# A change to a kernel

A Trainium2 kernel in Tile for eight cores. Each change is traced through the code before it is run; then its result is given, and at the end why.

## The inputs

The reference program's inputs, by name, type and shape, before any split over the cores:

~~~text
x: bfloat16 [64, 32, 256]
ctx_512: bfloat16 [64, 257, 128]
L0_xattn_Wq: bfloat16 [256, 1024]
L0_xattn_Wk: bfloat16 [128, 1024]
L0_xattn_Wv: bfloat16 [128, 1024]
L0_xattn_Wo: bfloat16 [1024, 256]
L0_xattn_bo: bfloat16 [256]
L0_attn_Wq: bfloat16 [256, 256]
L0_attn_bq: bfloat16 [256]
L0_attn_Wk: bfloat16 [256, 256]
L0_attn_bk: bfloat16 [256]
L0_attn_Wv: bfloat16 [256, 256]
L0_attn_bv: bfloat16 [256]
L0_attn_Wo: bfloat16 [256, 256]
L0_attn_bo: bfloat16 [256]
L0_attn_nrope_freq: bfloat16 [1]
L0_ffn_Wr: bfloat16 [8, 256]
L0_ffn_br: bfloat16 [8]
L0_ffn_Wl1: bfloat16 [8, 256, 1024]
L0_ffn_bl1: bfloat16 [8, 1024]
L0_ffn_Wl2: bfloat16 [8, 512, 256]
L0_ffn_bl2: bfloat16 [8, 256]
L0_ffn_biases_N: bfloat16 [8]
~~~

## The kernel

This version passes the check below.

~~~python
import math
import concourse.bass as bass
from concourse import mybir
F32 = mybir.dt.float32
BF16 = mybir.dt.bfloat16
U32 = mybir.dt.uint32
I32 = mybir.dt.int32
AF = mybir.ActivationFunctionType
OP = mybir.AluOpType
AX = mybir.AxisListType
NB = 8
NQ = 32
NK = 257
KT = [(0, 86), (86, 86), (172, 85)]
H = 16
NE = 8
def input_shard_spec():
    s8 = ("core_a", "core_b", "hbm")
    return {"x": (s8, None, None), "ctx_512": (s8, None, None)}
def kernel(tc, ins, outs):
    nc = tc.nc
    x_d, ctx_d = ins["x"], ins["ctx_512"]
    out_d = outs[0]
    P = 128
    import contextlib
    with contextlib.ExitStack() as es:
        wp = es.enter_context(tc.tile_pool(name="wp", bufs=1))
        wk = es.enter_context(tc.tile_pool(name="wk", bufs=2))
        ps = es.enter_context(tc.tile_pool(name="ps", bufs=1, space=bass.MemoryType.PSUM))
        def psS(shape, dt=F32, name="psS"):
            return ps.tile(shape, dt, tag="S", bufs=3, name=name)
        def psT(shape, dt=F32, name="psT"):
            return ps.tile(shape, dt, tag="T", bufs=2, name=name)
        def psO(shape, dt=F32, name="psO"):
            return ps.tile(shape, dt, tag="O", bufs=1, name=name)
        def psM(shape, dt=F32, name="psM", c=0):
            return ps.tile(shape, dt, tag=f"M{c}", bufs=1, name=name)
        frq = wp.tile([P, 1], BF16, name="frq")
        x_sb = wp.tile([P, 2, 256], BF16, name="x_sb")
        wk_sb = wp.tile([P, 1024], BF16, name="wk_sb")
        wq_sb = wp.tile([P, 2, 1024], BF16, name="wq_sb")
        ctx_sb = wp.tile([P, NB, 3, 128], BF16, name="ctx_sb")
        ctx_tail = wp.tile([8, 128], BF16, name="ctx_tail")
        ctxT = wp.tile([P, 1, NB * NK], BF16, name="ctxT")
        ctx_rows = ctx_d[:, :, :].rearrange("b k c -> (b k) c")
        wv_sb = wp.tile([P, 1024], BF16, name="wv_sb")
        wo_sb = wp.tile([P, 8, 256], BF16, name="wo_sb")
        w2_sb = wp.tile([P, 2, 768], BF16, name="w2_sb")
        wo2_sb = wp.tile([P, 2, 256], BF16, name="wo2_sb")
        def load_ctx(eng, kt, hf):
            k0, kn = KT[kt]
            eng.dma_start(out=ctx_sb[:kn, 4 * hf:4 * hf + 4, kt, :], in_=ctx_d[4 * hf:4 * hf + 4, k0:k0 + kn, :].rearrange("b p c -> p b c"))
        brow = wp.tile([1, 256 + 768 + 256], BF16, name="brow")
        rrow = wp.tile([1, 2, 2 * NE], BF16, name="rrow")
        nc.vector.memset(rrow[:], 0.0)
        wr_sb = wp.tile([NE, 256], BF16, name="wr_sb")
        bl1_sb = wp.tile([64, 128], BF16, name="bl1_sb")
        bl2_sb = wp.tile([NE, 256], BF16, name="bl2_sb")
        nc.sync.dma_start(out=x_sb[:], in_=x_d[:, :, :].rearrange("b q d -> (b q) d").rearrange("(h p) d -> p h d", p=P))
        nc.scalar.dma_start(out=frq[:], in_=ins["L0_attn_nrope_freq"][:].unsqueeze(0).to_broadcast([P, 1]))
        nc.sync.dma_start(out=wq_sb[:], in_=ins["L0_xattn_Wq"].rearrange("(k p) n -> p k n", p=P))
        nc.scalar.dma_start(out=wk_sb[:], in_=ins["L0_xattn_Wk"][:, :])
        nc.scalar.dma_start(out=bl1_sb[:], in_=ins["L0_ffn_bl1"].rearrange("e (k p) -> (e k) p", p=P))
        nc.scalar.dma_start(out=wr_sb[:], in_=ins["L0_ffn_Wr"][:, :])
        nc.sync.dma_start_transpose(out=ctxT[:, :, 0:2048], in_=ctx_rows[0:2048, :])
        for kt in range(3):
            load_ctx(nc.sync, kt, 0)
        nc.sync.dma_start(out=ctx_tail[:], in_=ctx_rows[2048:2056, :])
        for kt in range(3):
            load_ctx(nc.sync, kt, 1)
        nc.sync.dma_start(out=wv_sb[:], in_=ins["L0_xattn_Wv"][:, :])
        nc.sync.dma_start(out=wo_sb[:], in_=ins["L0_xattn_Wo"].rearrange("(k p) n -> p k n", p=P))
        nc.sync.dma_start(out=brow[:, 0:256], in_=ins["L0_xattn_bo"][:].unsqueeze(0))
        for i, n in enumerate(["Wq", "Wk", "Wv"]):
            nc.sync.dma_start(out=w2_sb[:, :, i * 256:(i + 1) * 256], in_=ins["L0_attn_" + n].rearrange("(k p) n -> p k n", p=P))
        for off, n in [(256, "L0_attn_bq"), (512, "L0_attn_bk"), (768, "L0_attn_bv"), (1024, "L0_attn_bo")]:
            nc.sync.dma_start(out=brow[:, off:off + 256], in_=ins[n][:].unsqueeze(0))
        nc.sync.dma_start(out=wo2_sb[:], in_=ins["L0_attn_Wo"].rearrange("(k p) n -> p k n", p=P))
        nc.sync.dma_start(out=rrow[:, 1, NE:2 * NE], in_=ins["L0_ffn_biases_N"][:].unsqueeze(0))
        for a in range(2):
            nc.sync.dma_start(out=rrow[:, 0, a * NE:(a + 1) * NE], in_=ins["L0_ffn_br"][:].unsqueeze(0))
        nc.sync.dma_start(out=bl2_sb[:], in_=ins["L0_ffn_bl2"][:, :])
        wl1_sb, wl2_sb = [], []
        for e in range(NE):
            a = wp.tile([P, 2, 1024], BF16, name=f"wl1_{e}")
            nc.sync.dma_start(out=a[:], in_=ins["L0_ffn_Wl1"][e].rearrange("(k p) n -> p k n", p=P))
            wl1_sb.append(a)
            b = wp.tile([P, 4, 256], BF16, name=f"wl2_{e}")
            nc.sync.dma_start(out=b[:], in_=ins["L0_ffn_Wl2"][e].rearrange("(k p) n -> p k n", p=P))
            wl2_sb.append(b)
        nc.scalar.preload_act_table_set("silu_and_others")
        def make_ident(t, n):
            nc.gpsimd.memset(t, 0.0)
            nc.gpsimd.affine_select(out=t, in_=t, compare_op=OP.not_equal, fill=1.0, base=0, pattern=[[-1, n]], channel_multiplier=1)
        warm = wp.tile([P, 512], BF16, name="warm")
        nc.vector.memset(warm[:], 0.0)
        idb = wp.tile([P, P], BF16, name="idb")
        make_ident(idb[:], P)
        mhalf = wp.tile([P, 2], F32, name="mhalf")
        nc.gpsimd.memset(mhalf[:], -0.5)
        iota_p = wp.tile([P, 1], I32, name="iota_p")
        nc.gpsimd.iota(iota_p[:], pattern=[[0, 1]], base=0, channel_multiplier=1)
        io8i = wp.tile([P, 16], I32, name="io8i")
        nc.gpsimd.iota(io8i[:], pattern=[[1, 16]], base=0, channel_multiplier=0)
        ones_r = wp.tile([1, P], BF16, name="ones_r")
        nc.gpsimd.memset(ones_r[:], 1.0)
        idf = wp.tile([P, P], F32, name="idf")
        make_ident(idf[:], P)
        Pts = []
        for i in range(3):
            t = wp.tile([P, 4, NK + 1], BF16, name=f"Pt{i}")
            nc.gpsimd.memset(t[:, :, NK:NK + 1], 0.0)
            Pts.append(t)
        def layernorm(src, out_ap, tagp):
            st = wk.tile([P, 6], F32, tag=tagp + "st", name="st")
            nc.vector.bn_stats(out=st[:], in_=src)
            mv = wk.tile([P, 2], F32, tag=tagp + "mv", name="mv")
            nc.vector.bn_aggr(out=mv[:], in_=st[:])
            ve = wk.tile([P, 1], F32, tag=tagp + "ve", name="ve")
            nc.gpsimd.tensor_scalar(out=ve[:], in0=mv[:, 1:2], scalar1=1e-5, scalar2=None, op0=OP.add)
            rs = wk.tile([P, 1], F32, tag=tagp + "rs", name="rs")
            nc.gpsimd.tensor_tensor(out=rs[:], in0=ve[:], in1=mhalf[:, 0:1], op=OP.pow)
            yield
            nc.vector.tensor_scalar(out=out_ap, in0=src, scalar1=mv[:, 0:1], scalar2=rs[:, 0:1], op0=OP.subtract, op1=OP.mult)
        def mm(out, lhsT, rhs, start=True, stop=True):
            nc.tensor.matmul(out, lhsT, rhs, start=start, stop=stop)
        ENG = mybir.EngineType
        xn1T = wp.tile([P, 2, 2, P], BF16, name="xn1T")
        wkT = wp.tile([P, 8, P], BF16, name="wkT")
        qT = wp.tile([P, 2, 8, P], BF16, name="qT")
        QT = wp.tile([P, NB, H, NQ], BF16, name="QT")
        mv1 = wp.tile([P, 2, 2], F32, name="mv1")
        ve1 = wp.tile([P, 2], F32, name="ve1")
        rs1 = wp.tile([P, 2], F32, name="rs1")
        pos_i = wp.tile([P, 1], I32, name="pos_i")
        io16 = wp.tile([P, 16], F32, name="io16")
        nexp = wp.tile([P, 4], F32, name="nexp")
        rpw = wp.tile([P, 4], F32, name="rpw")
        for j in range(4):
            nc.gpsimd.memset(nexp[:, j:j + 1], -(1 << j) / 16.0)
        base_t = wp.tile([P, 1], F32, name="base_t")
        base_b = wp.tile([P, 4], F32, name="base_b")
        ang = wp.tile([P, 16], F32, name="ang")
        acs = wp.tile([P, 16], F32, name="acs")
        sn = wp.tile([P, 16], F32, name="sn")
        cs = wp.tile([P, 16], F32, name="cs")
        ropeC = wp.tile([P, 2, 16], F32, name="ropeC")
        ropeS = wp.tile([P, 2, 16], F32, name="ropeS")
        mask4f = wp.tile([P, 4], F32, name="mask4f")
        mask4 = wp.tile([P, 4, NQ], BF16, name="mask4")
        def ctx_tail_tr():
            pt = psM([P, 8], BF16, name="ctxps")
            nc.tensor.transpose(pt[:], ctx_tail[:], idb[:8, :8])
            nc.vector.tensor_copy(out=ctxT[:, 0, 2048:2056], in_=pt[:])
        def xn_tr(hf):
            xn = wk.tile([P, 256], BF16, tag="xn1", name="xn1")
            nc.vector.tensor_scalar(out=xn[:], in0=x_sb[:, hf, :], scalar1=mv1[:, hf, 0:1], scalar2=rs1[:, hf:hf + 1], op0=OP.subtract, op1=OP.mult)
            pt = psM([P, 2, P], BF16, name="xn1ps")
            for k in range(2):
                nc.tensor.transpose(pt[:, k, :], xn[:, k * P:(k + 1) * P], idb[:])
            nc.vector.tensor_copy(out=xn1T[:, :, hf, :], in_=pt[:])
        def q_proj(hf, g):
            pq = psS([P, 4, P], name="pq")
            for i in range(4):
                for k in range(2):
                    mm(pq[:, i, :], wq_sb[:, k, (4 * g + i) * P:(4 * g + i + 1) * P], xn1T[:, k, hf, :], k == 0, k == 1)
            (nc.scalar.copy if g == 0 else nc.vector.tensor_copy)(out=qT[:, hf, 4 * g:4 * g + 4, :], in_=pq[:])
        def qk_proj(hf, g, par):
            pq = psS([P, 4, P], name="pq2")
            for i in range(4):
                mm(pq[:, i, :], wkT[par * 64:(par + 1) * 64, 4 * g + i, :], qT[par * 64:(par + 1) * 64, hf, 4 * g + i, :])
            dst = QT[:, 4 * hf:4 * hf + 4].rearrange("p b (k two) q -> p two k b q", two=2)[:, par, 4 * g:4 * g + 4]
            src = pq[:].rearrange("p i (b q) -> p i b q", q=NQ)
            if (g == 0) if hf == 0 else (par == 0):
                nc.scalar.mul(out=dst, in_=src, mul=0.125)
            else:
                nc.vector.tensor_scalar(out=dst, in0=src, scalar1=0.125, scalar2=None, op0=OP.mult)
        def startup():
            wps = psM([P, 512], name="wps")
            for i in range(8):
                mm(wps[:], warm[:, 0:P], warm[:])
            V = nc.vector
            V.tensor_scalar(out=pos_i[:], in0=iota_p[:], scalar1=31, scalar2=None, op0=OP.bitwise_and)
            V.tensor_scalar(out=ang[:, 0:1], in0=pos_i[:], scalar1=2.0 * math.pi / 31.0, scalar2=None, op0=OP.mult)
            nc.scalar.activation(out=base_t[:], in_=frq[:], func=AF.Tanh, scale=0.5)
            for hf in range(2):
                st = wk.tile([P, 6], F32, tag="st1", name="st1")
                V.bn_stats(out=st[:], in_=x_sb[:, hf, :])
                V.bn_aggr(out=mv1[:, hf, :], in_=st[:])
            V.tensor_scalar(out=ve1[:], in0=mv1[:, :, 1], scalar1=1e-5, scalar2=None, op0=OP.add)
            V.tensor_scalar(out=base_b[:], in0=base_t[:].to_broadcast([P, 4]), scalar1=1700.0, scalar2=10000.0, op0=OP.mult, op1=OP.add)
            nc.gpsimd.tensor_tensor(out=rs1[:], in0=ve1[:], in1=mhalf[:], op=OP.pow)
            nc.gpsimd.tensor_tensor(out=rpw[:], in0=base_b[:], in1=nexp[:], op=OP.pow)
            xn_tr(0)
            pt = psT([P, 8, P], BF16, name="wkps")
            for k in range(8):
                nc.tensor.transpose(pt[:, k, :], wk_sb[:, k * P:(k + 1) * P], idb[:])
            def grow(j):
                n = 1 << j
                V.tensor_scalar(out=ang[:, n:2 * n], in0=ang[:, 0:n], scalar1=rpw[:, j:j + 1], scalar2=None, op0=OP.mult)
            PI_ = 3.1415925
            grow(0)
            grow(1)
            q_proj(0, 0)
            V.tensor_copy(out=wkT[:], in_=pt[:])
            grow(2)
            grow(3)
            q_proj(0, 1)
            V.tensor_scalar(out=ang[:], in0=ang[:], scalar1=-math.pi, scalar2=PI_, op0=OP.add, op1=OP.min)
            V.tensor_scalar(out=ang[:], in0=ang[:], scalar1=-PI_, scalar2=None, op0=OP.max)
            V.scalar_tensor_tensor(out=acs[:], in0=ang[:], scalar=-1.0, in1=ang[:], op0=OP.mult, op1=OP.min)
            V.tensor_scalar(out=acs[:], in0=acs[:], scalar1=math.pi / 2, scalar2=None, op0=OP.add)
            qk_proj(0, 0, 0)
            qk_proj(0, 0, 1)
            nc.scalar.activation(out=sn[:], in_=ang[:], func=AF.Sin)
            nc.scalar.activation(out=cs[:], in_=acs[:], func=AF.Sin)
            nc.scalar.preload_act_table_set("exp_and_others")
            qk_proj(0, 1, 0)
            qk_proj(0, 1, 1)
        def late_consts():
            nc.vector.tensor_copy(out=io16[:], in_=io8i[:])
            for i in range(2):
                nc.vector.tensor_scalar(out=ropeC[:, i, :], in0=cs[:], scalar1=-1.0, scalar2=None, op0=OP.mult)
            nc.vector.tensor_copy(out=ropeS[:, 0, :], in_=sn[:])
            nc.vector.tensor_scalar(out=ropeS[:, 1, :], in0=sn[:], scalar1=-1.0, scalar2=None, op0=OP.mult)
            nc.vector.tensor_reduce(out=mask4f[:], in_=idf[:].rearrange("p (b k) -> p b k", k=32), axis=AX.X, op=OP.add)
            nc.gpsimd.tensor_copy(out=mask4[:], in_=mask4f[:].unsqueeze(2).to_broadcast([P, 4, NQ]))
        x3all = wp.tile([P, 2, 8, 256], BF16, name="x3all")
        wrT = wp.tile([P, 2, 2, NE], BF16, name="wrT")
        bl1T = wp.tile([P, 64], F32, name="bl1T")
        def prep_router():
            pt = psM([P, 2, NE], BF16, name="wrps")
            for k in range(2):
                nc.tensor.transpose(pt[:, k, :], wr_sb[:, k * P:(k + 1) * P], idb[:NE, :NE])
            nc.vector.tensor_copy(out=wrT[:], in_=pt[:].unsqueeze(2).to_broadcast([P, 2, 2, NE]))
            pt = psM([P, 64], BF16, name="blps")
            nc.tensor.transpose(pt[:], bl1_sb[:], idb[:64, :64])
            nc.vector.tensor_copy(out=bl1T[:], in_=pt[:])
        ao = [wp.tile([P, 8, P], BF16, name=f"ao{hf}") for hf in range(2)]
        st = {}
        last_exp, pe_exp, last_ot, last_ao = [None], [None], [None], [None]
        def stB(b, t):
            hf, bb = divmod(b, 4)
            Pt = Pts[b % 3]
            if t == 0:
                st[b] = (wk.tile([P, 4], F32, tag="nm", bufs=3, name="nm"), wk.tile([P, 4], F32, tag="sm", bufs=3, name="sm"), wk.tile([P, 4], F32, tag="rc", bufs=3, name="rc"))
            nm, sm, rc = st[b]
            s = psS([P, NK], name="s")
            mm(s[:], QT[:, b, 4 * t:4 * t + 4, :].rearrange("p h q -> p (h q)"), ctxT[:, 0, b * NK:(b + 1) * NK])
            nc.vector.tensor_reduce(out=nm[:, t:t + 1], in_=s[:], axis=AX.X, op=OP.max, negate=True)
            last_exp[0] = nc.scalar.activation(out=Pt[:, t, 0:NK], in_=s[:], func=AF.Exp, bias=nm[:, t:t + 1], accum_out=sm[:, t:t + 1])
        def stN(b, u, eng=None):
            Pt = Pts[b % 3]
            nm, sm, rc = st[b]
            t = 2 * u
            nc.vector.reciprocal(out=rc[:, t:t + 2], in_=sm[:, t:t + 2])
            if eng is None:
                nc.gpsimd.tensor_tensor(out=Pt[:, t:t + 2, 0:NK], in0=Pt[:, t:t + 2, 0:NK], in1=rc[:, t:t + 2].unsqueeze(2).to_broadcast([P, 2, NK]), op=OP.mult)
            else:
                for w in range(t, t + 2):
                    nc.vector.tensor_scalar(out=Pt[:, w, 0:NK], in0=Pt[:, w, 0:NK], scalar1=rc[:, w:w + 1], scalar2=None, op0=OP.mult)
        def stC(b, u):
            Pt = Pts[b % 3]
            if u == 0:
                st[b, "PT"] = wk.tile([P, 3, 512], BF16, tag="PT", bufs=2, name="PT")
            pt = psT([86, 3, 256], BF16, name="ptps")
            for t in range(2):
                for kt in range(3):
                    nc.tensor.transpose(pt[:, kt, t * P:(t + 1) * P], Pt[:, 2 * u + t, kt * 86:(kt + 1) * 86], idb[:])
            nc.vector.tensor_copy(out=st[b, "PT"][:86, :, u * 256:(u + 1) * 256], in_=pt[:])
        def stO(b):
            PT = st[b, "PT"]
            o = psO([P, H, NQ], name="o")
            for kt, (k0, kn) in enumerate(KT):
                mm(o[:].rearrange("p h q -> p (h q)"), ctx_sb[:kn, b, kt, :], PT[:kn, kt, :], kt == 0, kt == 2)
            OT = wk.tile([P, H, NQ], BF16, tag="OT", bufs=2, name="OT")
            last_ot[0] = nc.scalar.copy(out=OT[:], in_=o[:])
            st[b, "OT"] = OT
        def stD(b):
            hf, bb = divmod(b, 4)
            OT = st[b, "OT"]
            pv = psO([P, 8, NQ], name="pv")
            for par in range(2):
                for i in range(8):
                    h = 2 * i + par
                    mm(pv[par * 64:(par + 1) * 64, i, :], wv_sb[:, h * 64:(h + 1) * 64], OT[:, h, :])
            last_ao[0] = nc.scalar.copy(out=ao[hf][:, :, bb * NQ:(bb + 1) * NQ], in_=pv[:])
        def xattn_gen():
            for i in range(10):
                c = i - 1
                d = i - 2
                if i < 8:
                    stB(i, 0)
                if 0 <= c < 8:
                    stN(c, 1, 1 if c == 7 else None)
                if i < 8:
                    stB(i, 1)
                yield
                if d >= 0:
                    stO(d)
                    yield
                if i < 8:
                    stB(i, 2)
                if 0 <= c < 8:
                    stC(c, 0)
                    yield
                if i < 8:
                    stB(i, 3)
                    stN(i, 0)
                yield
                if d >= 0:
                    stD(d)
                    if d == 3:
                        yield "D3"
                if 0 <= c < 8:
                    stC(c, 1)
                yield
            yield "D7"
        def xproj(hf):
            px = psM([P, 256], name="px", c=hf)
            for k in range(8):
                mm(px[:], ao[hf][:, k, :], wo_sb[:, k, :], k == 0, False)
            mm(px[:], ones_r[:], brow[:, 0:256], False, True)
            x1 = wk.tile([P, 256], F32, tag="x1", name="x1")
            nc.vector.tensor_tensor(out=x1[:], in0=px[:], in1=x_sb[:, hf, :], op=OP.add)
            return x1
        def selfattn(hf, x1):
            xn = wk.tile([P, 256], BF16, tag="xn2", name="xn2")
            yield from layernorm(x1[:], xn[:], "l2")
            yield
            pt = psM([P, 2, P], BF16, name="xn2ps", c=hf)
            for k in range(2):
                nc.tensor.transpose(pt[:, k, :], xn[:, k * P:(k + 1) * P], idb[:])
            xT = wk.tile([P, 2, P], BF16, tag="xn2T", name="xn2T")
            nc.scalar.copy(out=xT[:], in_=pt[:])
            yield
            pqk = psM([P, 8, 64], name="pqk", c=hf)
            pqkf = pqk[:].rearrange("p h d -> p (h d)")
            for k in range(2):
                mm(pqkf, xT[:, k, :], w2_sb[:, k, 0:512], k == 0, False)
            mm(pqkf, ones_r[:], brow[:, 256:768], False, True)
            pv = psM([P, 256], name="pv2", c=hf)
            for k in range(2):
                mm(pv[:], xT[:, k, :], w2_sb[:, k, 512:768], k == 0, False)
            mm(pv[:], ones_r[:], brow[:, 768:1024], False, True)
            v = wk.tile([P, 256], BF16, tag="v", name="v")
            nc.scalar.copy(out=v[:], in_=pv[:])
            qk = wk.tile([P, 8, 64], BF16, tag="qk", name="qk")
            nc.scalar.copy(out=qk[:, :, 0:32], in_=pqk[:, :, 0:32])
            t1 = wk.tile([P, 8, 2, 16], F32, tag="t1", name="t1")
            t2 = wk.tile([P, 8, 2, 16], F32, tag="t2", name="t2")
            sp = pqk[:, :, 32:64].rearrange("p h (t j) -> p h t j", t=2)
            nc.vector.tensor_tensor(out=t1[:], in0=sp, in1=ropeC[:].unsqueeze(1).to_broadcast([P, 8, 2, 16]), op=OP.mult)
            nc.vector.tensor_tensor(out=t2[:], in0=sp[:, :, ::-1, :], in1=ropeS[:].unsqueeze(1).to_broadcast([P, 8, 2, 16]), op=OP.mult)
            nc.vector.tensor_tensor(out=qk[:, :, 32:64].rearrange("p h (t j) -> p h t j", t=2), in0=t1[:], in1=t2[:], op=OP.add)
            yield
            pt = psM([64, 8, P], BF16, name="qkps", c=hf)
            for h in range(8):
                nc.tensor.transpose(pt[:, h, :], qk[:, h, :], idb[:])
            qkT = wk.tile([64, 8, P], BF16, tag="qkT", name="qkT")
            nc.vector.tensor_copy(out=qkT[:], in_=pt[:])
            yield
            sc = psM([P, 4, NQ], name="sc", c=hf)
            for b in range(4):
                for h in range(4):
                    mm(sc[b * 32:(b + 1) * 32, h, :], qkT[:, h, b * 32:(b + 1) * 32], qkT[:, 4 + h, b * 32:(b + 1) * 32])
            mx = wk.tile([P, 4], F32, tag="mx", name="mx")
            nc.vector.tensor_reduce(out=mx[:], in_=sc[:], axis=AX.X, op=OP.max)
            sd = wk.tile([P, 4, NQ], F32, tag="sd", name="sd")
            nc.vector.tensor_tensor(out=sd[:], in0=sc[:], in1=mx[:].unsqueeze(2).to_broadcast([P, 4, NQ]), op=OP.subtract)
            yield
            pe = wk.tile([P, 4, NQ], F32, tag="pe", name="pe")
            if hf == 0:
                pe_exp[0] = nc.scalar.activation(out=pe[:], in_=sd[:], func=AF.Exp, scale=0.125)
            else:
                tt = wk.tile([P, 4, NQ], F32, tag="tt", name="tt")
                nc.scalar.activation(out=tt[:], in_=sd[:], func=AF.Tanh, scale=0.0625)
                dn = wk.tile([P, 4, NQ], F32, tag="dn", name="dn")
                nc.vector.tensor_scalar(out=dn[:], in0=tt[:], scalar1=-1.0, scalar2=1.0, op0=OP.mult, op1=OP.add)
                nc.vector.reciprocal(out=dn[:], in_=dn[:])
                nc.vector.scalar_tensor_tensor(out=pe[:], in0=tt[:], scalar=1.0, in1=dn[:], op0=OP.add, op1=OP.mult)
            yield
            sm = wk.tile([P, 4], F32, tag="sm2", name="sm2")
            nc.vector.tensor_reduce(out=sm[:], in_=pe[:], axis=AX.X, op=OP.add)
            nc.vector.reciprocal(out=sm[:], in_=sm[:])
            at = wk.tile([P, 4, NQ], BF16, tag="at", name="at")
            nc.vector.tensor_tensor(out=at[:], in0=pe[:], in1=sm[:].unsqueeze(2).to_broadcast([P, 4, NQ]), op=OP.mult)
            aT = wk.tile([P, 4, NQ], BF16, tag="aT", name="aT")
            nc.vector.transpose(out=aT[:].rearrange("p h q -> p (h q)"), in_=at[:].rearrange("p h q -> p (h q)"))
            bd = wk.tile([P, 4, 4, NQ], BF16, tag="bd", name="bd")
            nc.vector.tensor_tensor(out=bd[:], in0=aT[:].unsqueeze(2).to_broadcast([P, 4, 4, NQ]), in1=mask4[:].unsqueeze(1).to_broadcast([P, 4, 4, NQ]), op=OP.mult)
            yield
            po = psM([P, 2, P], name="po", c=hf)
            for h in range(4):
                mm(po[(h % 2) * 64:(h % 2) * 64 + 64, h // 2, :], v[:, h * 64:(h + 1) * 64], bd[:, h].rearrange("p b q -> p (b q)"))
            ao = wk.tile([P, 2, P], BF16, tag="ao2", name="ao2")
            nc.scalar.copy(out=ao[:], in_=po[:])
            yield
            px = psS([P, 256], name="px2") if hf == 0 else psM([P, 256], name="px2", c=0)
            mm(px[:], ones_r[:], brow[:, 1024:1280], True, False)
            for k in range(2):
                mm(px[:], ao[:, k, :], wo2_sb[:, k, :], False, k == 1)
            x2 = wk.tile([P, 256], F32, tag="x2", name="x2")
            nc.vector.tensor_tensor(out=x2[:], in0=px[:], in1=x1[:], op=OP.add)
            return x2
        def router(hf, x2):
            xn = wk.tile([P, 256], F32, tag="xn3", name="xn3")
            yield from layernorm(x2[:], xn[:], "l3")
            yield
            pt = psM([P, 2, P], F32, name="xn3ps", c=hf)
            for k in range(2):
                nc.tensor.transpose(pt[:, k, :], xn[:, k * P:(k + 1) * P], idf[:])
            xTb = wk.tile([P, 2, P], BF16, tag="xn3Tb", name="xn3Tb")
            nc.scalar.copy(out=xTb[:], in_=pt[:])
            xTl = wk.tile([P, 2, P], BF16, tag="xn3Tl", name="xn3Tl")
            nc.vector.tensor_tensor(out=xTl[:], in0=pt[:], in1=xTb[:], op=OP.subtract)
            yield
            pr = psM([P, 2, NE], F32, name="prt", c=hf)
            prf = pr[:].rearrange("p a e -> p (a e)")
            mm(prf, ones_r[:], rrow[:, 0], True, False)
            mm(prf, ones_r[:], rrow[:, 1], False, False)
            for k in range(2):
                mm(prf, xTb[:, k, :], wrT[:, k].rearrange("p a e -> p (a e)"), False, False)
            for k in range(2):
                mm(prf, xTl[:, k, :], wrT[:, k].rearrange("p a e -> p (a e)"), False, k == 1)
            yield
            t8 = wk.tile([P, 8], F32, tag="t8", name="t8")
            nc.vector.max(out=t8[:], in_=pr[:, 1])
            i8 = wk.tile([P, 8], U32, tag="i8", name="i8")
            nc.vector.max_index(out=i8[:], in_max=t8[:], in_values=pr[:, 1])
            if8 = wk.tile([P, 8], F32, tag="if8", name="if8")
            nc.vector.tensor_copy(out=if8[:], in_=i8[:])
            m2 = wk.tile([P, NE], F32, tag="m2", name="m2")
            nc.vector.tensor_scalar(out=m2[:], in0=io16[:, 0:8], scalar1=if8[:, 1:2], scalar2=None, op0=OP.is_equal)
            df = wk.tile([P, NE], F32, tag="df", name="df")
            nc.vector.scalar_tensor_tensor(out=df[:], in0=io16[:, 0:8], scalar=if8[:, 0:1], in1=m2[:], op0=OP.is_equal, op1=OP.subtract)
            dsx = wk.tile([P, NE], F32, tag="dsx", name="dsx")
            ds = wk.tile([P, 1], F32, tag="ds", name="ds")
            nc.vector.scalar_tensor_tensor(out=dsx[:], in0=df[:], scalar=1.0, in1=pr[:, 0], op0=OP.mult, op1=OP.mult, accum_out=ds[:])
            yield
            th = wk.tile([P, 1], F32, tag="th", name="th")
            nc.scalar.activation(out=th[:], in_=ds[:], func=AF.Tanh, scale=0.5)
            yield
            sm = wk.tile([P, NE], F32, tag="sm3", name="sm3")
            nc.vector.scalar_tensor_tensor(out=sm[:], in0=m2[:], scalar=2.0, in1=df[:], op0=OP.mult, op1=OP.add)
            ew = wk.tile([P, NE], BF16, tag="ew", name="ew")
            nc.vector.scalar_tensor_tensor(out=ew[:], in0=df[:], scalar=th[:, 0:1], in1=sm[:], op0=OP.mult, op1=OP.add)
            yield
            G = wk.tile([P, NE, P], BF16, tag="G", name="G")
            for g in range(2):
                pg = psM([P, 4, P], name="pg", c=hf)
                for i in range(4):
                    mm(pg[:, i, :], ew[:, 4 * g + i:4 * g + i + 1].to_broadcast([P, P]), idb[:])
                nc.scalar.mul(out=G[:, 4 * g:4 * g + 4, :], in_=pg[:], mul=0.5)
            yield
            pw = psM([NE, P], BF16, name="pw", c=hf)
            nc.tensor.transpose(pw[:], ew[:], idb[:])
            ewT = wk.tile([NE, P], BF16, tag="ewT", name="ewT")
            nc.vector.tensor_scalar(out=ewT[:], in0=pw[:], scalar1=0.5, scalar2=None, op0=OP.mult)
            return xTb, G, ewT, x2
        NLATE = 3
        def expert_gen(hf, xTb, G, ewT, x2):
            y = (psO if hf == 0 else psM)([P, 256], name="y")
            mm(y[:], ewT[:], bl2_sb[:], True, False)
            pend = []
            def ymm(e, u):
                for k in range(4):
                    mm(y[:], u[:, k, :], wl2_sb[e][:, k, :], False, e == NE - 1 and k == 3)
            for e in range(NE):
                pa = psS([P, 4, P], name="pa")
                sa = wk.tile([P, 4, P], BF16, tag="sa", bufs=3, name="sa")
                sg = wk.tile([P, 4, P], BF16, tag="sg", bufs=3, name="sg")
                u = wk.tile([P, 4, P], BF16, tag="u", bufs=3, name="u")
                pe_bias = False
                nsp = 2 if hf == 0 else 0
                def up(p, off):
                    if pe_bias:
                        c = e * 8 + off
                        mm(p[:].rearrange("p a b -> p (a b)"), bl1_sb[:], idb[:64, c:c + 4].unsqueeze(2).to_broadcast([64, 4, P]), True, False)
                    for i in range(4):
                        for k in range(2):
                            mm(p[:, i, :], wl1_sb[e][:, k, (off + i) * P:(off + i + 1) * P], xTb[:, k, :], k == 0 and not pe_bias, k == 1 and (i == 3 or not pe_bias))
                up(pa, 0)
                if pe_bias:
                    nc.scalar.activation(out=sa[:], in_=pa[:], func=AF.Silu)
                else:
                    for i in range(4):
                        nc.scalar.activation(out=sa[:, i, :], in_=pa[:, i, :], func=AF.Silu, bias=bl1T[:, e * 8 + i:e * 8 + i + 1])
                late = e < NLATE or (hf == 1 and e == NE - 1)
                if late:
                    ur = wk.tile([P, 4, P], BF16, tag="ur", bufs=NLATE, name="ur")
                else:
                    for g in range(2):
                        nc.gpsimd.tensor_tensor(out=sg[:, 2 * g:2 * g + 2], in0=sa[:, 2 * g:2 * g + 2], in1=G[:, e, :].unsqueeze(1).to_broadcast([P, 2, P]), op=OP.mult)
                yield
                pb = psT([P, 4, P], name="pb1")
                up(pb, 4)
                yield
                if len(pend) > 1:
                    ymm(*pend.pop(0))
                if pe_bias:
                    nc.vector.tensor_tensor(out=u[:], in0=pb[:], in1=sg[:], op=OP.mult)
                else:
                    if nsp:
                        bs = wk.tile([P, 2, P], BF16, tag="bs", bufs=3, name="bs")
                        for i in range(nsp):
                            nc.scalar.activation(out=bs[:, i, :], in_=pb[:, i, :], func=AF.Identity, bias=bl1T[:, e * 8 + 4 + i:e * 8 + 5 + i])
                        nc.vector.tensor_tensor(out=(ur if late else u)[:, 0:nsp, :], in0=bs[:], in1=(sa if late else sg)[:, 0:nsp, :], op=OP.mult)
                    for i in range(nsp, 4):
                        nc.vector.scalar_tensor_tensor(out=(ur if late else u)[:, i, :], in0=pb[:, i, :], scalar=bl1T[:, e * 8 + 4 + i:e * 8 + 5 + i], in1=(sa if late else sg)[:, i, :], op0=OP.add, op1=OP.mult)
                        if late and e == NE - 1 and i % 2 == 1:
                            nc.vector.tensor_tensor(out=u[:, i - 1:i + 1], in0=ur[:, i - 1:i + 1], in1=G[:, e, :].unsqueeze(1).to_broadcast([P, 2, P]), op=OP.mult)
                    if late and e < NLATE:
                        (nc.vector if e % 2 == 0 else nc.gpsimd).tensor_tensor(out=u[:], in0=ur[:], in1=G[:, e, :].unsqueeze(1).to_broadcast([P, 4, P]), op=OP.mult)
                pend.append((e, u))
                yield
            while pend:
                ymm(*pend.pop(0))
            nc.vector.tensor_tensor(out=x3[hf][:], in0=y[:], in1=x2[:], op=OP.add)
            yield
        x3 = [wp.tile([P, 256], BF16, name=f"x3_{hf}") for hf in range(2)]
        def gather(hf, np_):
            n = P // np_
            rows = [slice(i * n, (i + 1) * n) for i in range(np_)]
            ov = out_d[:, :, :].rearrange("b q d -> (b q) d").rearrange("(r h p) d -> h p r d", h=2, p=P)
            with tc.collective(replica_groups=[list(range(8))], shared_outs=[x3all[r, hf] for r in rows], sems=np_) as cc:
                for r, sem in zip(rows, cc.sems):
                    cc.remote_dma_broadcast_einops(x3all[r, hf], x3[hf][r], remote_sem=sem, repeat="R p f -> S p R f")
                for r, sem in zip(rows, cc.sems):
                    cc.wait_inc(sem, 16, acquire=[x3all[r, hf]])
                    nc.sync.dma_start(out=ov[hf][r], in_=x3all[r, hf])
        res = {}
        def chain_gen(hf):
            x1 = xproj(hf)
            if hf == 0:
                nc.gpsimd.tensor_copy(out=x3all[0:1, :, 0, 0:1], in_=x1[0:1, 0:2].unsqueeze(2))
            yield
            x2 = yield from selfattn(hf, x1)
            yield
            res[hf] = yield from router(hf, x2)
        def prep_gen():
            xn_tr(1)
            yield
            for g in range(2):
                q_proj(1, g)
                yield
            for g in range(2):
                for par in range(2):
                    qk_proj(1, g, par)
                    yield
            late_consts()
            ctx_tail_tr()
            yield
            prep_router()
        def merge(main, sides, ratio, until=None):
            cnt = 0
            for tag in main:
                cnt += 1
                if tag is not None:
                    if tag == until:
                        return
                if cnt % ratio == 0 and sides:
                    if next(sides[0], "end") == "end":
                        sides.pop(0)
        def drain(sides):
            while sides:
                for g in list(sides):
                    if next(g, "end") == "end":
                        sides.remove(g)
        with tc.manual_schedule(engines={ENG.PE, ENG.DVE, ENG.Activation, ENG.Pool}):
            startup()
        if True:
            xg = xattn_gen()
            next(xg)
            next(xg)
            wp1 = psM([P, 512], name="wp1", c=1)
            for i in range(12):
                mm(wp1[:, 0:256], warm[:, 0:P], QT[:, 0, 0:8, :].rearrange("p h q -> p (h q)"))
            sides = [prep_gen()]
            merge(xg, sides, 1, "D3")
            sides.append(chain_gen(0))
            drain(sides)
            sides = []
            merge(xg, sides, 1, "D7")
            wp3 = psS([P, 512], name="wp3")
            for i in range(3):
                mm(wp3[:, 0:256], warm[:, 0:P], Pts[1][:, 3, 0:256])
            with tc.issue_after(last_ot[0].ins):
                for i in range(4):
                    mm(wp3[:, 0:256], warm[:, 0:P], Pts[1][:, 3, 0:256])
            c1 = chain_gen(1)
            while 0 not in res:
                pass
            with tc.issue_after(pe_exp[0].ins), tc.issue_after(last_ao[0].ins):
                nc.scalar.preload_act_table_set("silu_and_others")
            drain([c1])
            wp2 = psS([P, 512], name="wp2")
            for i in range(10):
                mm(wp2[:, 0:256], warm[:, 0:P], ao[1][:, 0:2, :].rearrange("p a b -> p (a b)"))
            merge(expert_gen(0, *res[0]), [], 2)
            merge(expert_gen(1, *res[1]), [], 2)
        gather(0, 1)
        gather(1, 4)
~~~

## The check

Each version is built for the chip and then run in the instruction-level simulator with its race detector on. The run must end, and the outputs must be finite and agree with the reference within bounds. A version can fail by a data race, a semaphore race, a deadlock, NaN or inf, wrong values, a read of memory that it has not written, or a refusal by the build. The simulator fills memory that was never written with NaN and refuses most reads of bytes that still belong to an earlier tile. Tile gives a tile its slot at its first write; tiles of one tag take their slots in the order in which the code first writes them, while other ready work may be reordered; a deadlock over slots is found when the kernel is built. The race detector takes semaphore waits and drains, with what follows from them, as order. Queue order serves between TensorE's matmuls and transposes, except in the row-tile case below; on another engine it does not order a compute instruction's write after an earlier compute instruction's read, whatever the distance. It also counts as data races, when nothing orders them, two engines on one PSUM bank and 32-partition quadrant, reads included; two matmuls from different row tiles of one tiling mode into one bank and quadrant; and two Pool instructions in which different Q7 cores both read or both write the same 16 partitions, the cores being counted from each operand's start partition. A wait on an engine's compute instruction covers its earlier compute instructions. Most reads of SBUF or PSUM bytes last written under another tensor's name are refused, padding included.

## Change 1, to the kernel above

~~~diff
--- before.py
+++ after.py
@@ -354,16 +354,17 @@
             nc.vector.tensor_tensor(out=t2[:], in0=sp[:, :, ::-1, :], in1=ropeS[:].unsqueeze(1).to_broadcast([P, 8, 2, 16]), op=OP.mult)
             nc.vector.tensor_tensor(out=qk[:, :, 32:64].rearrange("p h (t j) -> p h t j", t=2), in0=t1[:], in1=t2[:], op=OP.add)
             yield
-            pt = psM([64, 8, P], BF16, name="qkps", c=hf)
-            for h in range(8):
-                nc.tensor.transpose(pt[:, h, :], qk[:, h, :], idb[:])
-            qkT = wk.tile([64, 8, P], BF16, tag="qkT", name="qkT")
+            pt = psM([P, 4, P], BF16, name="qkps", c=hf)
+            for h in range(4):
+                nc.tensor.transpose(pt[:, h, :], qk[:, 2 * h:2 * h + 2, :].rearrange("p h d -> p (h d)"), idb[:])
+            qkT = wk.tile([P, 4, P], BF16, tag="qkT", name="qkT")
             nc.vector.tensor_copy(out=qkT[:], in_=pt[:])
             yield
             sc = psM([P, 4, NQ], name="sc", c=hf)
             for b in range(4):
                 for h in range(4):
-                    mm(sc[b * 32:(b + 1) * 32, h, :], qkT[:, h, b * 32:(b + 1) * 32], qkT[:, 4 + h, b * 32:(b + 1) * 32])
+                    r = slice((h % 2) * 64, (h % 2) * 64 + 64)
+                    mm(sc[b * 32:(b + 1) * 32, h, :], qkT[r, h // 2, b * 32:(b + 1) * 32], qkT[r, 2 + h // 2, b * 32:(b + 1) * 32])
             mx = wk.tile([P, 4], F32, tag="mx", name="mx")
             nc.vector.tensor_reduce(out=mx[:], in_=sc[:], axis=AX.X, op=OP.max)
             sd = wk.tile([P, 4, NQ], F32, tag="sd", name="sd")
~~~

### Trace

**Step 1. The diff, hunk by hunk.**
- `pt` ("qkps", tag `M{hf}`, one slot) goes from [64, 8, P] BF16 to [P, 4, P] BF16.
- The eight transposes of `qk[:, h, :]` become four, each of a head pair `qk[:, 2h:2h+2, :]` flattened to 128 columns.
- `qkT` (pool `wk`, tag "qkT", two slots) goes from [64, 8, P] to [P, 4, P].
- The score matmuls into `sc` (tag `M{hf}`) now take operands from partitions `r`, 0..63 for even `h` and 64..127 for odd `h`, at indices `h // 2` and `2 + h // 2`.

**Step 2. Does the paired transpose fit and carry the right data?**
`qk` is [P, 8, 64], so heads 2h and 2h+1 are adjacent and the flattened input is [128, 128] with unit step. The output `pt[:, h, :]` is [128, 128] BF16, as input and `idb` are. Per partition `pt` holds 4*128*2 = 1024 bytes, within one 2 KiB bank. All 128 partitions of all four indices are written, and `nc.vector.tensor_copy(out=qkT[:], in_=pt[:])` reads exactly that. No unwritten byte is read.

**Step 3. Space and slots.**
`qkT` falls from 2048 to 1024 bytes per partition per slot. The tag order on `M{hf}` is unchanged: pqk, pv2, qkps, sc, po. Each earlier tile's readers come before the next tile's first write in program order, so no new slot cycle appears.

**Step 4. Do the indices select the right heads?**
Transposed index j holds heads 2j (partitions 0..63) and 2j+1 (64..127).
- h = 0: `r` = 0..63, query index 0 is head 0; key index 2 is head 4.
- h = 1: `r` = 64..127, query index 0 is head 1; key index 2 is head 5.
- h = 2: `r` = 0..63, index 1 is head 2; key index 3 is head 6.
- h = 3: `r` = 64..127, index 1 is head 3; key index 3 is head 7.

These match the old `qkT[:, h]` and `qkT[:, 4 + h]`. Both operands start on the same partition, 0 or 64, which are legal starts for a 64-row contraction. Values are right if the order is right.

**Step 5. Which array tiles do the score matmuls use?**
Each has K = 64 and M = 32. The output `sc[b * 32:(b + 1) * 32, h, :]` starts at partition 32b, so the column tile is b. The row tile comes from where the operands start: row 0 for h = 0 and 2, row 64 for h = 1 and 3. Before the change every one of the sixteen took rows 0..63.

For b = 0 the sequence is:
- h = 0: row tile 0, quadrant 0, bytes 0..127 of the bank.
- h = 1: row tile 64, quadrant 0, bytes 128..255 of the same bank.
- h = 2: row tile 0 again; h = 3: row tile 64 again.

Trip b = 2 alternates the same way in quadrant 2, and b = 3 does so in quadrant 3. `sc` is [P, 4, 32] F32, 512 bytes, so all sixteen share one bank.

**Step 6. Is there anything that orders h = 0 against h = 1?**
Both are TensorE instructions with disjoint output columns and no semaphore between them in the printed code. Tile gives two TensorE instructions queue order only. The Trainium skill's page on PSUM states that different row tiles may not access one bank at the same time and that software must synchronise them; two such writes into one bank and quadrant raise a collision or give silently wrong sums. The check also exempts row tiles from queue order and counts this as a data race. Disjoint columns do not help, since the conflict goes by bank and quadrant.

**Step 7. Does another place in the kernel keep row tiles apart, showing how it could be closed?**
`qk_proj` also uses `par * 64` row halves, but each call takes its own `psS` tile, hence another bank. In `stD` and `po`, the 64-partition halves are on the output side with full 128-row contraction, so the row tile does not vary. None of these separates the two row halves inside `sc`.

**Step 8. Remaining places.**
The readers of `sc`, `tensor_reduce` and `tensor_tensor` on VectorE, follow the last matmuls by a Tile dependency. `start=True` on each matmul clears bits in its quadrant, but every group is a single matmul, so no partial sum is lost.

**Step 9. Weighing.**
Shapes, space, head indices and slot order close. The one fault is the pair of unordered row tiles writing one bank and quadrant in `sc`. It occurs for every b in `chain_gen(0)` already, with neighbouring matmuls on the same queue, so no schedule avoids it. The forecast is a data race reported at the first score matmuls with h = 0 and h = 1.

Verdict before the run: it fails with a data race (chance of passing: 4 in 100).

### Result

The version failed with a data race.

~~~text
concourse.bass_interp.WorkerRaceCondition: Worker process crashed during simulation: 1 (exit code 1), 2 (exit code 1), 3 (exit code 1), 4 (exit code 1), 5 (exit code 1), 6 (exit code 1), 7 (exit code 1), 8 (exit code 1)
Worker 1 raised bass_rust.PsumBankConflict: PSUM bank conflict (core 0): PE WRITE(sc_777) and the earlier PE WRITE(sc_777) both use PSUM bank 0, partitions 0-31, and nothing orders them: the earlier instruction is PE instruction #706 and engine PE is only synchronized with PE instructions through #704. PSUM collision: two Tensor Engine matmuls from different row tiles (stationary operands at SBUF partitions 0 and 64, tiling mode 64x32) write the same PSUM bank quadrant (partitions 0-31 and 0-31) without ordering. The PE array runs different row tiles of one tiling mode concurrently; on trn2 th [cut]
Prior Instruction I-778 :  PE Matmult out=[dt.float32@sc_777_set:[[128, 32], [1, 32]]] in=[dt.bfloat16@qkT_775_set+256:[[512, 64], [1, 32]], dt.bfloat16@qkT_775_set:[[512, 64], [1, 32]]] start_tensor_calc=True stop_tensor_calc=True tile_size=(64, 32) tile_position=(0, 0) ldweights=False  layer=timed_kernel
Current Instruction I-779 :  PE Matmult out=[dt.float32@sc_777_set+32:[[128, 32], [1, 32]]] in=[dt.bfloat16@qkT_775_set+33024:[[512, 64], [1, 32]], dt.bfloat16@qkT_775_set+32768:[[512, 64], [1, 32]]] start_tensor_calc=True stop_tensor_calc=True tile_size=(64, 32) tile_position=(64, 0) ldweights=False  layer=timed_kernel
Prior Instruction Traceback:
File "kernel.py", line 583, in kernel
drain(sides)
File "kernel.py", line 569, in drain
if next(g, "end") == "end":
File "kernel.py", line 539, in chain_gen
x2 = yield from selfattn(hf, x1)
File "kernel.py", line 367, in selfattn
mm(sc[b * 32:(b + 1) *
~~~

## Trying a fix

Step 6 found it. I-778 is h = 0, b = 0 at tile position (0, 0), PE #706; I-779 is h = 1 at (64, 0). Both write sc_777, bank 0, partitions 0-31, with PE synchronized only through #704. Each row half needs its own bank.

~~~diff
--- before.py
+++ after.py
@@ -361,13 +361,15 @@
             nc.vector.tensor_copy(out=qkT[:], in_=pt[:])
             yield
-            sc = psM([P, 4, NQ], name="sc", c=hf)
+            sc = [psM([P, 2, NQ], name="sc", c=hf), psT([P, 2, NQ], name="sc1")]
             for b in range(4):
                 for h in range(4):
                     r = slice((h % 2) * 64, (h % 2) * 64 + 64)
-                    mm(sc[b * 32:(b + 1) * 32, h, :], qkT[r, h // 2, b * 32:(b + 1) * 32], qkT[r, 2 + h // 2, b * 32:(b + 1) * 32])
+                    mm(sc[h % 2][b * 32:(b + 1) * 32, h // 2, :], qkT[r, h // 2, b * 32:(b + 1) * 32], qkT[r, 2 + h // 2, b * 32:(b + 1) * 32])
             mx = wk.tile([P, 4], F32, tag="mx", name="mx")
-            nc.vector.tensor_reduce(out=mx[:], in_=sc[:], axis=AX.X, op=OP.max)
+            for par in range(2):
+                nc.vector.tensor_reduce(out=mx[:, 2 * par:2 * par + 2], in_=sc[par][:], axis=AX.X, op=OP.max)
             sd = wk.tile([P, 4, NQ], F32, tag="sd", name="sd")
-            nc.vector.tensor_tensor(out=sd[:], in0=sc[:], in1=mx[:].unsqueeze(2).to_broadcast([P, 4, NQ]), op=OP.subtract)
+            for par in range(2):
+                nc.vector.tensor_tensor(out=sd[:].rearrange("p (k two) q -> p two k q", two=2)[:, par], in0=sc[par][:], in1=mx[:, 2 * par:2 * par + 2].unsqueeze(2).to_broadcast([P, 2, NQ]), op=OP.subtract)
             yield
             pe = wk.tile([P, 4, NQ], F32, tag="pe", name="pe")
~~~

Even heads write the M bank and odd heads a T bank, so no bank sees both row tiles. The eight PSUM banks stay as allotted. At both uses the earlier T tiles already have their readers in the code, and later ones wait only for the VectorE subtraction, so no slot cycle is seen. The strided view returns heads to order 0 to 3. The remaining risk is a hidden second fault or the view. Chance of passing: 91 in 100.

The patched version passed the check.

The run confirms that the scores race no more and that no second fault showed; the patched version was not run on a chip. The patch cures the fault and keeps the paired transposes and row halves. It gives up a T slot during the scores and doubles the VectorE reductions and subtractions of `sc`. "Each row half needs its own bank" is too strong: an order between the halves would also serve. No other place needs mending.

## Why change 1 failed

The deciding rule stands in the Trainium skill's PSUM page and in the check: matmuls from different row tiles of one tiling mode need an order of their own on one bank and quadrant. Before the change every score matmul took partitions 0..63, hence one row tile, for which queue order serves.

The hazard is real on trn2: the page measured error 1004 from four fp32 columns per matmul, and each matmul here writes 32. This kernel on a chip: not run.

The trace in hindsight. The forecast of the trace was right, by the true cause. Steps 5 and 6 decided it.

Step 3 is false where it says "Each earlier tile's readers come before the next tile's first write in program order". `pqk` is read by `nc.scalar.copy(out=qk[:, :, 0:32], ...)` and by the `t1` and `t2` products, all written after the `pv2` matmuls of the same one-slot tag. The change leaves that stretch alone, and the patched version has it too.

Step 7 is false where it says of `qk_proj` that each call has its own tile, "hence another bank". The eight calls share the three slots of tag `S`, so a bank comes round again. What keeps the row tiles apart there is the slot: a later tile's first write waits for the copy out of the earlier tile, and that copy has waited for its matmuls.

To carry over. When a small-contraction matmul is repacked so that its operands start at different partitions, list the row tile of each matmul against its output bank and quadrant; different row tiles of one tiling mode writing one bank and quadrant need an order of their own, even at disjoint columns.
